# A change to a kernel

A Trainium2 kernel in raw Bass. Each change is traced through the code before it is run; then its result is given, and at the end why.

## The inputs

From the reference program:

~~~python
kernel_name = 'mk_decoder_postln_d2_seqx_r8_c8c1a5'
~~~

The reference program's inputs, by name, type and shape:

~~~text
x: float32 [8, 128, 128]
ctx_768: float32 [8, 120, 96]
L0_attn_W_qkv: float32 [768, 128]
L0_attn_W_proj: float32 [128, 256]
L0_attn_lambda_q1: float32 [8]
L0_attn_lambda_q2: float32 [8]
L0_attn_lambda_k1: float32 [8]
L0_attn_lambda_k2: float32 [8]
L0_xattn_Wq: float32 [128, 128]
L0_xattn_bq: float32 [128]
L0_xattn_Wk: float32 [96, 128]
L0_xattn_bk: float32 [128]
L0_xattn_Wv: float32 [96, 128]
L0_xattn_bv: float32 [128]
L0_ffn_router_w: float32 [128, 8]
L0_ffn_w1: float32 [8, 128, 512]
L0_ffn_w2: float32 [8, 512, 128]
L1_attn_Wqkv: float32 [16, 128, 24]
L1_attn_bqkv: float32 [16, 24]
L1_attn_Wout: float32 [128, 128]
L1_attn_bout: float32 [128]
L1_xattn_w_q: float32 [128, 1024]
L1_xattn_w_kv: float32 [96, 2048]
L1_xattn_w_out: float32 [1024, 128]
L1_xattn_b_out: float32 [128]
L1_ffn_router_w: float32 [128, 16]
L1_ffn_router_b: float32 [16]
L1_ffn_w1: float32 [16, 128, 256]
L1_ffn_b1: float32 [16, 256]
L1_ffn_w2: float32 [16, 256, 128]
L1_ffn_b2: float32 [16, 128]
~~~

## The kernel

This version passes the check below. Parts that the changes do not touch are left out, as marked.

~~~python
from contextlib import ExitStack
import numpy as np
import concourse.bass as bass
from concourse import mybir
F32 = mybir.dt.float32
BF16 = mybir.dt.bfloat16
ALU = mybir.AluOpType
ACT = mybir.ActivationFunctionType
AX = mybir.AxisListType
P = 128
B = 8
T = B * P
# ... lines 13 to 15 left out
NH = 16
# ... lines 17 to 21 left out
E1 = 16
# ... lines 23 to 28 left out
RING = 4
# ... lines 30 to 35 left out
C_EOFF = C_R16 + B * E1
C_SLOT = C_EOFF + B * E0
C_ALL = C_SLOT + E0
def constant_table():
# ... lines 40 to 53 left out
    t[:, C_R16:C_R16 + B * E1] = (np.arange(B * E1) % E1 != 0)[None, :]
# ... lines 55 to 57 left out
class Chain:
# ... lines 59 to 69 left out
    def leave(self, times):
        self.n = self.entered + times * self.stride
def decoder_kernel(nc, d, out):
    with ExitStack() as ctx:
# ... lines 74 to 82 left out
        racc = sb("racc", [P, B, P])
# ... lines 84 to 95 left out
        before = w2a[:].rearrange("p e f n -> p (e f n)")
# ... lines 97 to 101 left out
        rw1, rb1, b2s = sb("rw1", [P, E1]), sb("rb1", [P, E1]), sb("b2s", [E1, P])
# ... lines 103 to 121 left out
        sm = sb("sm", [P, 12, 128])
        smb = sb("smb", [P, 2, B * E0], BF16)
        arena = sb("arena", [P, 14976])
# ... lines 125 to 157 left out
        def bank(n, k=1):
            return ps[:, n, :] if k == 1 else ps[:, n:n + k, :].rearrange("p a b -> p (a b)")
# ... lines 160 to 166 left out
        def early(n, k):
            return isinstance(n, int) and n < k
        def late_head(n, count):
            return isinstance(n, int) and n >= count
# ... lines 171 to 204 left out
        A, D = Heads("a", 0), Heads("d", NH // RING)
        ln_var, ln_rstd, ln_out, ln_tp, ln_xT = (sem("ln_" + n) for n in ("var", "rstd", "out", "tp", "xT"))
# ... lines 207 to 216 left out
        e_w = [sem("e_w0"), sem("e_w1")]
        (e_q, e_k, e_v, e_qc, e_kc, e_vc, e_s, e_max, e_sub, e_exp, e_rz, e_norm, e_pt, e_ptc, e_pv, e_oc, e_zero, e_wo, e_y) = (
            sem("e_" + n) for n in ("q", "k", "v", "qc", "kc", "vc", "s", "max", "sub", "exp", "rz", "norm", "pt", "ptc",
                                    "pv", "oc", "zero", "wo", "y"))
        woE = oT[:, 0:4, :, :].rearrange("p a b c -> p (a b) c")
        g_w1, g_w2 = ([sem(f"g_{n}_{k}") for k in range(2)] for n in ("w1", "w2"))
        g_log, g_sub, g_exp, g_c, g_ct, g_ctc, g_b2, g_up, g_gelu, g_dn, g_acc, g_out = (
# ... lines 224 to 226 left out
        def _(sp):
            def load(dst, src, signal):
                sp.dma_start(dst, src).then_inc(signal, 16)
# ... lines 230 to 246 left out
            for dst, n, w in ((bvD, "bvD", P), (boD, "boD", P), (boE, "boE", P), (rb1, "rb1", E1)):
                load(dst[:], d[n].to_broadcast([P, w]), ld_d)
            def keep(a, n, p, dst):
                sp.wait_ge((a.hi, a.mid, a.lo)[p], n + 1)
                sp.dma_start(dst, part[:, n, p, :]).then_inc(a.kept, 16)
            def load_stacks(a, h, slot, base, count):
                head = PARTS * HD * 2 * T
                sp.dma_start(keys_of[slot][0:ROWS], bass.AP(
                    base, h * head + count * head, [[0, PARTS], [2 * T, PARTS * HD], [1, 2 * T]])).then_inc(a.stack[slot], 16)
                for p in range(PARTS):
                    sp.dma_start(queries_of[slot][p * PARTS * HD:(p + 1) * PARTS * HD], bass.AP(
                        base, h * head + p * HD * 2 * T, [[0, PARTS], [2 * T, HD], [1, 2 * T]])
                    ).then_inc(a.stack[slot], 16)
            def move_maxima(a, made, slot):
                sp.wait_ge(a.mc, made)
                sp.dma_start(queries_of[slot][MROW:MROW + PARTS], mT[:, slot % 2, :]).then_inc(a.mrow[slot], 16)
            def heads(a, count, base):
                sp.wait_ge(a.kept, 16 * (12 if count == NH else 6))
                sp.wait_ge(zeros, 4)
                sp.wait_ge(fixed, 2 if count == NH else 11)
                for h in range(RING):
                    load_stacks(a, h, h, base, count)
                move_maxima(a, 1, 0)
                with sp.Fori(0, count // RING - 1) as i:
                    later = [sp.snap(i * RING + (u + RING)) for u in range(RING)]
                    made = [sp.snap(i * RING + (u + 2)) for u in range(RING)]
                    used = [sp.snap(i * (4 * RING) + 4 * (u + 1)) for u in range(RING)]
                    for u in range(RING):
                        move_maxima(a, made[u], (u + 1) % RING)
                        sp.wait_ge(a.st, used[u])
                        load_stacks(a, later[u], u, base, count)
                for u in range(RING - 1):
                    move_maxima(a, count - RING + u + 2, u + 1)
            for n, p in ((0, 0), (1, 0), (0, 1), (2, 0), (1, 1), (0, 2), (3, 0), (2, 1), (1, 2), (3, 1), (2, 2), (3, 2)):
                t, c = divmod(n, 2)
                keep(A, n, p, bass.AP(
                    stackA, t * NH * PARTS * HD * 2 * T + p * HD * 2 * T + c * T,
                    [[PARTS * HD * 2 * T, NH], [2 * T, HD], [1, T]]))
            heads(A, NH, stackA)
            sp.wait_ge(A.st, 4 * NH)
            load(w1a[:], d["w1a"], ld_f)
            sp.wait_ge(b_pv, 3)
            load(w2a[:], d["w2a"], ld_f)
            for p in range(PARTS):
                for t in range(2):
                    keep(D, t, p, bass.AP(
                        stackD, (t * PAIRS * PARTS + p) * 2 * HD * T, [[PARTS * 2 * HD * T, PAIRS], [T, 2 * HD], [1, T]]))
            heads(D, PAIRS, stackD)
            def weights(pair, slot):
# ... lines 296 to 310 stand in the diff
                sp.dma_start(w1s[:, slot, :], d["w1b"][bass.ds(e, 1), :, :]).then_inc(g_w1[slot], 16)
                sp.dma_start(b1s[:, slot, :], d["b1"][bass.ds(e, 1), :, :]).then_inc(g_w1[slot], 16)
            def down_weights(e, slot):
                sp.dma_start(w2s[:, slot, :, :], d["w2b"][bass.ds(e, 1), :, :, :]).then_inc(g_w2[slot], 16)
            for e in range(2):
                up_weights(e, e)
                down_weights(e, e)
            with sp.Fori(0, E1 // 2 - 1) as i:
                nxt = [sp.snap(i * 2 + (u + 2)) for u in range(2)]
                done = [sp.snap(i * 8 + 4 * (u + 1)) for u in range(2)]
                used = [sp.snap(i * 4 + 2 * (u + 1)) for u in range(2)]
                for u in range(2):
                    sp.wait_ge(g_gelu, done[u])
                    up_weights(nxt[u], u)
                    sp.wait_ge(g_dn, used[u])
                    down_weights(nxt[u], u)
            for half in range(2):
                sp.wait_ge(ln_out, 2 * 5 + half + 1)
                sp.dma_start(out[:, 4 * half:4 * half + 4, :], xres[:, 4 * half:4 * half + 4, :]).then_inc(g_out, 16)
            sp.wait_ge(g_out, 32)
        @block.gpsimd
        def _(pool):
            for n, (tile, value) in enumerate((
                    (stk[MROW:MROW + PARTS, :, :, :], 1.0), (late[MROW:MROW + PARTS, 1], 1.0),
                    (onesb[:], 1.0), (onesf[:], 1.0), (mhalf[:], -0.5), (vB[:, :, P:P + 1], 1.0), (vs[:], 0.0),
                    (vs[:, :, :, :, 16:17], 1.0))):
                nc.gpsimd.memset(tile, value).then_inc(fixed, 1)
                pool.wait_ge(fixed, n + 1)
            pch = Chain(pool, pchain)
            for n in range(4):
                pool.wait_ge(A.mul, n + 1)
                op = ALU.subtract if n % 2 == 0 else ALU.add
                nc.gpsimd.tensor_tensor(rope[:, 2 * n, :], rope[:, 2 * n, :], rope[:, 2 * n + 1, :], op).then_inc(A.full, 1)
            def values(a, h, slot, width):
                if width == 16:
                    return nc.gpsimd.tensor_copy(vs[:, slot, 0, :, 0:16], vall[:, :, bass.ds(h * 16, 16)])
                return nc.gpsimd.tensor_copy(
                    vs[:, slot, :, :, 0:8].rearrange("p c b d -> p b c d"),
                    vall[:, :, bass.ds(h * 16, 16)].rearrange("p b (c d) -> p b c d", c=2))
            def split_maxima(a, n, slot):
                pool.wait_ge(a.max, 4 * n + 4)
                if not early(n, 2):
                    pool.wait_ge(a.mt, n - 1)
                m, parts = negm[:, slot, :], mparts[:, slot]
                pch(nc.gpsimd.tensor_tensor(parts[:, 0, :], m, zero[:], ALU.add))
# ... lines 356 to 358 left out
                pch(nc.gpsimd.tensor_tensor(parts[:, 1, :], mres[:], zero[:], ALU.add))
                pch.wait()
                nc.gpsimd.tensor_tensor(parts[:, 2, :], mres[:], parts[:, 1, :], ALU.subtract).then_inc(a.msplit, 1)
            def add_outputs(a, n, slot):
                pool.wait_ge(a.div, n + 1)
                second = ot[:, slot, B:2 * B, :]
                pch(nc.gpsimd.tensor_tensor(second, second, along(lams[:, 5:6].to_broadcast([P, B]), 16), ALU.mult))
                pch.wait()
                nc.gpsimd.tensor_tensor(oall[:, :, bass.ds(n * 16, 16)], ot[:, slot, 0:B, :], second, ALU.add
                                        ).then_inc(a.norm, 1)
            def heads(a, count, width):
                def step(n, slot):
                    if not late_head(n, count):
                        if not early(n, 2):
                            pool.wait_ge(a.pv, n - 1)
                        values(a, n, slot, width).then_inc(a.vs, 1)
                    if a is A and not early(n, 2):
                        add_outputs(a, n - 2, slot)
                    if not late_head(n + 2, count):
# ... lines 378 to 384 left out
                with pool.Fori(1, count // 2 - 1) as i:
# ... lines 386 to 388 left out
                    pch.leave(count // 2 - 2)
                for n in range(count - 2, count + (2 if a is A else 0)):
                    step(n, n % 2)
            def rsqrt(k, half):
                s = slice(4 * half, 4 * half + 4)
                pool.wait_ge(ln_var, 2 * k + half + 1)
                pch(nc.gpsimd.tensor_scalar(rstd[:, s], mv[:, s, 1], EPS, None, ALU.add))
                pch.wait()
                nc.gpsimd.tensor_tensor(rstd[:, s], rstd[:, s], mhalf[:, s], ALU.pow).then_inc(ln_rstd, 1)
            def add_bias(k, bias):
                pool.wait_ge(ln_xT, 2 * k)
                pool.wait_ge(ln_out, 2 * k)
                nc.gpsimd.tensor_tensor(xres[:], xres[:], over(bias[:], B), ALU.add).then_inc(resb, 1)
# ... lines 402 to 420 left out
            heads(D, PAIRS, 8)
            rsqrt(3, 0)
            rsqrt(3, 1)
            pool.wait_ge(D.lo, 2)
            pool.wait_ge(D.kept, 16 * 6)
# ... lines 426 to 431 left out
            def pair_norm(n, slot):
                for g in range(4):
                    pool.wait_ge(e_rz, n * 4 + g + 1)
                    weights = probs[:, slot, 4 * g:4 * g + 4, 0:L]
                    nc.gpsimd.tensor_tensor(weights, weights, along(rzE[:, slot, 4 * g:4 * g + 4], L), ALU.mult
                                            ).then_inc(e_norm, 1)
            with pool.Fori(0, PAIRS // 2) as i:
# ... lines 439 to 445 left out
        def _(pe):
            mm = nc.tensor.matmul
            def scores(a, n, slot, g, causal):
                if not early(4 * n + g, 2):
# ... lines 450 to 458 left out
            def scores_t(a, n, slot, g, causal):
                if not early(4 * n + g, 2):
# ... lines 461 to 470 left out
            def head_maxima(a, n, slot):
                pe.wait_ge(a.msplit, n + 1)
                if not early(n, 1):
                    pe.wait_ge(a.mc, n)
                mm(maxima_bank[0:PARTS * 16, :], mparts[:, slot % 2].rearrange("p a b -> p (a b)"), identb[:], start=True, stop=True).then_inc(a.mt, 1)
            def head_values(a, n, slot, pair):
                pe.wait_ge(a.vs, n + 1)
                pe.wait_ge(a.exp, 4 * n + 4)
                if not early(n, 2):
                    pe.wait_ge(a.ot, n - 1)
                for tile in range(16):
                    c, b = divmod(tile, B)
                    col = (c * 2 + b // 4) * P
                    last = mm(bank(BANK_O + slot % 2)[32 * (b % 4):32 * (b % 4) + 32, col:col + P],
                              vs[:, slot % 2, c if pair else 0, b, :], probs[:, slot % 2, tile, :], start=True, stop=True)
                last.then_inc(a.pv, 1)
            def head_token(a, n):
                pe.wait_ge(a.ot, n + 1)
                if not early(n, 1):
                    pe.wait_ge(a.div, n)
                for k in range(4):
                    last = nc.tensor.transpose(bank(BANK_M1)[:, k * P:(k + 1) * P], outT[:, k * P:(k + 1) * P], ident)
                last.then_inc(a.to, 1)
            def heads(a, count, pair, causal):
                def step(n, slot, turn):
                    ahead, after_ahead, before = ((slot + k) % RING for k in (1, 2, -1))
                    if not late_head(n + 2, count):
                        pe.wait_ge(a.stack[after_ahead], (a.turns + turn + (slot + 2) // RING) * 64)
                        scores(a, n + 2, after_ahead, 0, causal)
                        scores(a, n + 2, after_ahead, 1, causal)
                    if not late_head(n, count):
# ... lines 502 to 511 stand in the diff
                    if not late_head(n, count):
                        scores_t(a, n, slot, 2, causal)
                        scores_t(a, n, slot, 3, causal)
                    if not early(n, 1):
                        head_token(a, n - 1)
                for h in range(2):
                    pe.wait_ge(a.stack[h], (a.turns + 1) * 64)
                    for g in range(4):
                        scores(a, h, h, g, causal)
                head_maxima(a, 0, 0)
                for n in range(RING):
                    step(n, n, 1)
                if count > 2 * RING:
                    with pe.Fori(1, count // RING - 1) as i:
                        for u in range(RING):
                            step(i * RING + u, u, i + 1)
                for n in range(count - RING, count + 1):
                    step(n, n % RING, n // RING + 1)
            def finish(a, chunks, w):
                pe.wait_ge(a.norm, NH if chunks == 2 else PAIRS)
                per = 4 // chunks
                banks = (BANK_S, BANK_S + 1, BANK_T, BANK_T + 1)
                for g in range(B // per):
                    for k in range(per):
                        for c in range(chunks):
                            o = bank(banks[g])[:, (k * chunks + c) * P:(k * chunks + c + 1) * P]
# ... lines 538 to 553 left out
            def to_feature(k):
                for half in range(2):
                    to_feature_half(k, half)
# ... lines 557 to 586 left out
            to_feature(0)
# ... lines 588 to 611 left out
            to_feature(1)
# ... lines 613 to 632 left out
            for b in range(B):
                last = mm(bank(BANK_T + b // 4)[:, b % 4 * P:(b % 4 + 1) * P],
                          sm[:, 9, b:b + 1].to_broadcast([P, P]), ident, start=True, stop=True)
# ... lines 636 to 652 left out
                                  w2a[:, x, f, :], start=f == 0, stop=f == F0 - 1)
                    last.then_inc(f_dn, 1)
            pe.wait_ge(f_epart, 2)
            pe.wait_ge(f_selT, E0)
            for b in range(B):
                o = bank(BANK_O + b // 4)[:, b % 4 * P:(b % 4 + 1) * P]
                for e in range(E0):
                    for p in range(PARTS):
                        last = mm(o, selT[:, e, b * P:(b + 1) * P], epart[:, p, e, :],
                                  start=e == 0 and p == 0, stop=e == E0 - 1 and p == PARTS - 1)
                if b % 4 == 3:
                    last.then_inc(f_y, 1)
            pe.wait_ge(f_ehi, 2)
            to_feature(2)
            pe.wait_ge(f_r, 2)
            for t in range(2):
                for half in range(2):
                    pe.wait_ge(ln_xT, 4 + half + 1)
                    last = mm(bank(2 + 2 * t + half), wqkD[:, t, :], xT[:, half * HALF:(half + 1) * HALF],
                              start=True, stop=True)
                last.then_inc(D.qk, 1)
            for half in range(2):
                for k in range(4):
                    b = 4 * half + k
                    last = mm(bank(6 + half)[:, k * P:(k + 1) * P], xT[:, b * P:(b + 1) * P], wvD[:], start=True, stop=True)
                last.then_inc(D.vps, 1)
            pe.wait_ge(D.vall, 2)
# ... lines 680 to 697 stand in the diff
                        b = 4 * half + k
# ... lines 699 to 704 stand in the diff
                    pe.wait_ge(e_sub, n * 4 + g - 1)
                for k in range(4):
                    b, j = 2 * g + k // 2, k % 2
                    last = mm(bank(BANK_S + g % 2)[:, k * L:(k + 1) * L], qz[:, slot, b, j, :],
                              kE[:, slot, b * L:(b + 1) * L], start=True, stop=True)
                last.then_inc(e_s, 1)
            def pair_weights(n, slot, g):
                pe.wait_ge(e_norm, n * 4 + g + 1)
                if not early(4 * n + g, 2):
                    pe.wait_ge(e_ptc, n * 4 + g - 1)
                for k in range(4):
                    last = nc.tensor.transpose(bank(BANK_T + g % 2)[0:L, k * P:(k + 1) * P],
                                               probs[:, slot, 4 * g + k, 0:L], ident)
                last.then_inc(e_pt, 1)
            def pair_values(n, slot):
                pe.wait_ge(e_vc, n * 2 + 2)
                for half in range(2):
                    pe.wait_ge(e_ptc, n * 4 + 2 * half + 2)
                    if not early(n, 1):
                        pe.wait_ge(e_oc, n * 2 + half - 1)
                    for b in range(4 * half, 4 * half + 4):
                        for j in range(2):
                            last = mm(bank(BANK_O + half)[64 * j:64 * j + 64, b % 4 * P:(b % 4 + 1) * P],
                                      vE[:, slot, b, 64 * j:64 * j + 64], ptE[:, slot, 2 * b + j, :], start=True, stop=True)
                    last.then_inc(e_pv, 1)
            def pair_step(n, slot, turn, last=False):
                if last:
                    for g in range(4):
                        pair_weights(n, slot, g)
                else:
                    project(n + 1, 1 - slot, turn + slot)
                    for g in range(4):
                        pair_scores(n + 1, 1 - slot, g)
                        if g > 0:
# ... lines 739 to 746 stand in the diff
            pair_step(1, 1, 1)
            with pe.Fori(1, PAIRS // 2 - 1) as i:
                for u in range(2):
                    pair_step(i * 2 + u, u, i + 1)
            pair_step(PAIRS - 2, 0, PAIRS // 2)
            pair_step(PAIRS - 1, 1, PAIRS // 2, last=True)
            pe.wait_ge(e_oc, 2 * PAIRS)
            pe.wait_ge(e_wo, 16)
            for half in range(2):
                for k in range(4):
                    b = 4 * half + k
                    for p in range(PAIRS):
                        last = mm(bank(BANK_O + half)[:, k * P:(k + 1) * P], otall[:, p, b * P:(b + 1) * P], woE[:, p, :],
                                  start=p == 0, stop=p == PAIRS - 1)
                last.then_inc(e_y, 1)
            def up_half(e, slot, turn, half):
                pe.wait_ge(g_w1[slot], turn * 32)
                for f in range(F1):
                    u = F1 * half + f
                    if not early(e, 1):
                        pe.wait_ge(g_gelu, e * 4 + u - 3)
                    mm(bank(BANK_S + u), w1s[:, slot, f * P:(f + 1) * P], xT[:, half * HALF:(half + 1) * HALF],
                       start=True, stop=True).then_inc(g_up, 1)
            def up(e, slot, turn):
                for half in range(2):
                    up_half(e, slot, turn, half)
            def down(e, slot, turn, first=False):
                banks = (BANK_M0, BANK_O)[slot]
                pe.wait_ge(g_w2[slot], turn * 16)
                for half in range(2):
                    pe.wait_ge(g_gelu, e * 4 + 2 * half + 2)
                    if not first:
                        pe.wait_ge(g_acc, e * 2 + half - 1)
                    for k in range(4):
                        b = 4 * half + k
                        for f in range(F1):
                            last = mm(bank(banks + half)[:, k * P:(k + 1) * P], hid1[:, slot, f, b * P:(b + 1) * P],
                                      w2s[:, slot, f, :], start=f == 0, stop=f == F1 - 1)
                    last.then_inc(g_dn, 1)
# ... lines 786 to 789 left out
            for b in range(B):
                last = mm(bank(BANK_O)[:, b * E1:(b + 1) * E1], xT[:, b * P:(b + 1) * P], rw1[:], start=True, stop=True)
# ... lines 792 to 795 left out
            for half in range(2):
                for k in range(4):
                    b = 4 * half + k
                    last = nc.tensor.transpose(bank(BANK_O + half)[0:E1, k * P:(k + 1) * P], sm[:, 11, b * E1:(b + 1) * E1],
# ... lines 800 to 803 left out
            for half in range(2):
                for k in range(4):
                    b = 4 * half + k
                    last = mm(bank(BANK_O + half)[:, k * P:(k + 1) * P], oT[0:E1, b, 0, :], b2s[:], start=True, stop=True)
                last.then_inc(g_b2, 1)
            pe.wait_ge(g_acc, 2)
            down(1, 1, 1, first=True)
            with pe.Fori(1, E1 // 2 - 1) as i:
# ... lines 812 to 814 left out
            up(E1 - 1, 1, E1 // 2)
            down(E1 - 2, 0, E1 // 2)
            down(E1 - 1, 1, E1 // 2)
        @block.scalar
        def _(act):
# ... lines 820 to 828 left out
            def heads(a, count):
                def exponentials(n, slot, g):
                    act.wait_ge(a.st, 4 * n + g + 1)
                    if g == 0 and not early(n, 2):
                        act.wait_ge(a.pv, n - 1)
                    fn(probs[:, slot % 2, 4 * g:4 * g + 4, :], tiles(bank(BANK_T + g % 2), 4, P), ACT.Exp).then_inc(a.exp, 1)
                def copy_maxima(n, slot, moved):
                    act.wait_ge(a.mt, n + 1)
                    if not early(n, 2):
                        act.wait_ge(a.mrow[(slot - 2) % RING], (a.turns + moved) * 16)
                    fn(mT[:, slot % 2, :], maxima_bank[0:PARTS * 16, :], ACT.Copy).then_inc(a.mc, 1)
                def copy_outputs(n, slot):
                    act.wait_ge(a.pv, n + 1)
                    if not early(n, 1):
                        act.wait_ge(a.to, n)
                    fn(outT[:], bank(BANK_O + slot % 2), ACT.Copy).then_inc(a.ot, 1)
                def step(n, slot, turn):
                    if not late_head(n, count):
                        exponentials(n, slot, 0)
                        exponentials(n, slot, 1)
                    if not late_head(n + 1, count):
                        copy_maxima(n + 1, (slot + 1) % RING, turn if slot > 0 else turn - 1)
                    if not early(n, 1):
                        copy_outputs(n - 1, (slot - 1) % RING)
                    if not late_head(n, count):
# ... lines 854 to 858 left out
                if count > 2 * RING:
                    with act.Fori(1, count // RING - 1) as i:
# ... lines 861 to 864 left out
            def finish(a, chunks):
                per = 4 // chunks
                banks = (BANK_S, BANK_S + 1, BANK_T, BANK_T + 1)
                for g in range(B // per):
                    act.wait_ge(a.post, g + 1)
                    o = oT[:, g * per:(g + 1) * per, 0:chunks, :]
                    fn(o, bank(banks[g]).rearrange("p (a b c) -> p a b c", b=chunks, c=P), ACT.Copy).then_inc(a.postc, 1)
# ... lines 872 to 874 left out
            def feature_copies(k):
                for half in range(2):
                    feature_copy(k, half)
# ... lines 878 to 909 left out
            feature_copies(0)
# ... lines 911 to 921 left out
            for half in range(2):
                act.wait_ge(f_rest, half + 1)
                fn(half_of(xpart[:, 1], half), half_of(racc, half), ACT.Copy).then_inc(f_mid, 1)
            act.wait_ge(f_sub, 1)
            fn(sm[:, 1, 0:64], sm[:, 0, 0:64], ACT.Exp).then_inc(f_exp, 1)
            table_of(ACT.Gelu_apprx_tanh)
            act.wait_ge(f_xin, 1)
            for half in range(2):
                fn(xin[:, half * HALF:(half + 1) * HALF], bank(BANK_O + half), ACT.Copy).then_inc(f_xinc, 1)
            for half in range(2):
                act.wait_ge(f_srow, half + 1)
                fn(slotrow[:, half * HALF:(half + 1) * HALF], bank(BANK_T + half), ACT.Copy).then_inc(f_srowc, 1)
            def hi_part(half):
                act.wait_ge(f_dn, 4 * half + 4)
                fn(half_of(epart[:, 0], half), tiles(bank(BANK_M0 + half), 4, P), ACT.Copy).then_inc(f_ehi, 1)
            def mid_part(half):
                act.wait_ge(f_erest, half + 1)
                fn(half_of(epart[:, 1], half), half_of(eout, half), ACT.Copy).then_inc(f_emid, 1)
            for e in range(E0):
                act.wait_ge(f_up, e + 1)
                if e >= 2:
                    act.wait_ge(f_dn, e - 1)
                fn(hid0[:, e % 2, :], bank(BANK_S + e % 2), ACT.Gelu_apprx_tanh).then_inc(f_gelu, 1)
                if e == 5:
                    hi_part(0)
                if e == 6:
                    mid_part(0)
            hi_part(1)
            mid_part(1)
            table_of(ACT.Exp)
            feature_copies(2)
            for n in range(2):
                part_hi(D, n, rope[:, 2 * n, :])
            for n in range(2):
# ... lines 956 to 969 stand in the diff
                for half in range(2):
# ... lines 971 to 976 stand in the diff
                fn(tile, tile, ACT.Exp).then_inc(e_exp, 1)
            def pair_weights(n, slot, g):
                act.wait_ge(e_pt, n * 4 + g + 1)
                if g == 0 and not early(n, 2):
                    act.wait_ge(e_pv, 2 * (n - 1))
                fn(ptE[:, slot, 4 * g:4 * g + 4, :], tiles(bank(BANK_T + g % 2)[0:L, :], 4, P), ACT.Copy).then_inc(e_ptc, 1)
            def pair_outputs(n):
                for half in range(2):
                    act.wait_ge(e_pv, n * 2 + half + 1)
                    fn(otall[:, bass.ds(n, 1), half * HALF:(half + 1) * HALF].rearrange("p a b -> p (a b)"),
                       bank(BANK_O + half), ACT.Copy).then_inc(e_oc, 1)
            def pair_step(n, slot, last=False):
                if last:
                    for g in range(4):
                        pair_weights(n, slot, g)
                else:
                    if not early(n, 1):
                        act.wait_ge(e_pv, 2 * n)
                    copies(n + 1, 1 - slot)
                    pair_exps(n + 1, 1 - slot, 0)
                    pair_exps(n + 1, 1 - slot, 1)
                    pair_weights(n, slot, 0)
                    pair_exps(n + 1, 1 - slot, 2)
                    pair_weights(n, slot, 1)
                    pair_exps(n + 1, 1 - slot, 3)
# ... lines 1002 to 1009 stand in the diff
            pair_step(1, 1)
            with act.Fori(1, PAIRS // 2 - 1) as i:
                for u in range(2):
                    pair_step(i * 2 + u, u)
            pair_step(PAIRS - 2, 0)
            pair_step(PAIRS - 1, 1, last=True)
            feature_copies(4)
            def gelus(e, slot, first=False):
                for half in range(2):
                    for f in range(F1):
                        u = F1 * half + f
                        act.wait_ge(g_up, e * 4 + u + 1)
                        if u == 0 and not first:
                            act.wait_ge(g_dn, e * 2 - 2)
                        fn(hid1[:, slot, f, half * HALF:(half + 1) * HALF], bank(BANK_S + u), ACT.Gelu,
                           bias=b1s[:, slot, f:f + 1]).then_inc(g_gelu, 1)
            for e in range(2):
                act.wait_ge(g_w1[e], 32)
                gelus(e, e, first=True)
                if e == 0:
                    act.wait_ge(g_sub, 1)
                    fn(sm[:, 1, :], sm[:, 0, :], ACT.Exp).then_inc(g_exp, 1)
            for half in range(2):
                act.wait_ge(g_ct, half + 1)
                fn(oT[0:E1, 4 * half:4 * half + 4, 0, :], tiles(bank(BANK_O + half)[0:E1, :], 4, P), ACT.Copy).then_inc(g_ctc, 1)
            with act.Fori(1, E1 // 2) as i:
                for u in range(2):
# ... lines 1037 to 1039 left out
        def _(dve):
            dch = Chain(dve, dchain)
            tt, ts, stt = nc.vector.tensor_tensor, nc.vector.tensor_scalar, nc.vector.scalar_tensor_tensor
            def link(ins):
                dch(ins)
                dch.wait()
            def heads(a, count, finish_head):
                def maxima(n, slot, g):
                    dve.wait_ge(a.s, 4 * n + g + 1)
                    if g == 0 and not early(n, 2):
# ... lines 1050 to 1052 left out
                def step(n, slot):
                    ahead = (slot + 2) % RING
                    if not late_head(n + 2, count):
                        maxima(n + 2, ahead, 0)
                        maxima(n + 2, ahead, 1)
                    if not early(n, 2):
                        finish_head(n - 2, slot % 2)
                    if not late_head(n + 2, count):
                        maxima(n + 2, ahead, 2)
                        maxima(n + 2, ahead, 3)
# ... lines 1063 to 1067 left out
                if count > 2 * RING:
                    with dve.Fori(1, count // RING - 1) as i:
                        dch.enter(i, 1, RING)
                        for u in range(RING):
                            step(i * RING + u, u)
                        dch.leave(count // RING - 2)
                for n in range(count - RING, count + 2):
                    step(n, n % RING)
            def finish_a(n, slot):
                dve.wait_ge(A.to, n + 1)
                if not early(n, 2):
# ... lines 1079 to 1081 left out
                tt(ot[:, slot], o[:, :, 0:16], along(rz[:], 16), ALU.mult).then_inc(A.div, 1)
            def finish_d(n, slot):
                dve.wait_ge(D.to, n + 1)
                o = tiles(bank(BANK_M1), 16, 32)
                link(nc.vector.reciprocal(rz[:], o[:, :, 8]))
                tt(oall[:, :, bass.ds(n * 16, 16)].rearrange("p b (c d) -> p c b d", c=2),
                   o[:, :, 0:8].rearrange("p (c b) d -> p c b d", c=2),
                   along(rz[:], 8).rearrange("p (c b) d -> p c b d", c=2), ALU.mult).then_inc(D.div, 1)
            def ln_stats(k, half):
                s = range(4 * half, 4 * half + 4)
                for b in s:
                    dch(nc.vector.bn_stats(bst[:, b, :], racc[:, b, :]))
                dch.wait()
                for b in s:
                    last = nc.vector.bn_aggr(mv[:, b, :], bst[:, b, :])
                    if b < s[-1]:
                        dch(last)
                last.then_inc(ln_var, 1)
            def ln_apply(k, half):
                s = range(4 * half, 4 * half + 4)
                dve.wait_ge(ln_rstd, 2 * k + half + 1)
                for b in s:
                    last = ts(xres[:, b, :], racc[:, b, :], mv[:, b, 0:1], rstd[:, b:b + 1], ALU.subtract, ALU.mult)
                    if b < s[-1]:
                        dch(last)
# ... lines 1107 to 1112 left out
            def rotary(n, t0, cos, sin):
                mine, other = (t0, t0 + 2) if n % 2 == 0 else (t0 + 2, t0)
                for k, (at, table) in enumerate(((mine, cos), (other, sin))):
                    last = tt(rope[:, 2 * n + k, :].rearrange("p (a b) -> p a b", b=P),
                              bank(at, 2).rearrange("p (a b) -> p a b", b=P), over(con[:, table:table + P], B), ALU.mult)
                    if k == 0:
                        dch(last)
# ... lines 1120 to 1142 left out
            link(tt(lamin[:, 0:2, :], lamin[:, 0:2, :], lamin[:, 2:4, :], ALU.mult))
            nc.vector.tensor_reduce(lams[:, 0:2], lamin[:, 0:2, :], AX.X, ALU.add).then_inc(lam_sum, 1)
            dve.wait_ge(lam_exp, 1)
            link(tt(lams[:, 4:5], lams[:, 3:4], lams[:, 2:3], ALU.subtract))
            link(ts(lams[:, 5:6], lams[:, 4:5], -(0.8 - 0.6), None, ALU.add))
            heads(A, NH, finish_a)
            for half in range(2):
                dve.wait_ge(A.y, half + 1)
                link(tt(half_of(racc, half), tiles(bank(BANK_O + half), 4, P), half_of(xres, half), ALU.add))
# ... lines 1152 to 1154 left out
            for half in range(2):
                dve.wait_ge(b_q, half + 1)
                ts(qB[:, 4 * half:4 * half + 4, :], tiles(bank(BANK_S + half), 4, P), bqB[:, 0:1], float(P) ** -0.5,
                   ALU.add, ALU.mult).then_inc(b_qc, 1)
# ... lines 1159 to 1166 left out
            for g, (lo, hi) in enumerate(((0, 3), (3, 6), (6, 8))):
# ... lines 1168 to 1170 left out
                for b in range(lo, hi):
                    dch(stt(racc[:, b, :], o[:, b - lo, 0:P], rz[:, b:b + 1], xres[:, b, :], ALU.mult, ALU.add))
                if g == 1:
                    dch.wait()
                    ln_stats(1, 0)
            dch.wait()
# ... lines 1177 to 1180 left out
            for half in range(2):
                dve.wait_ge(f_hi, half + 1)
                tt(half_of(racc, half), half_of(xres, half), half_of(xpart[:, 0], half), ALU.subtract).then_inc(f_rest, 1)
            for half in range(2):
                dve.wait_ge(f_mid, half + 1)
                tt(half_of(xpart[:, 2], half), half_of(racc, half), half_of(xpart[:, 1], half), ALU.subtract
                   ).then_inc(f_part, 1)
            def by_token(n):
                return sm[:, n, 0:B * E0].rearrange("p (b e) -> p b e", e=E0)
# ... lines 1190 to 1193 left out
            link(nc.vector.tensor_reduce(sm[:, 5, 0:B], logits, AX.X, ALU.max))
            tt(by_token(0), logits, along(sm[:, 5, 0:B], E0), ALU.subtract).then_inc(f_sub, 1)
            link(tt(by_token(2), logits, along(sm[:, 5, 0:B], E0), ALU.is_equal))
            link(nc.vector.tensor_tensor_scan(sm[:, 3, 0:64], con[:, C_R8:C_R8 + 64], sm[:, 2, 0:64], 0.0, ALU.mult, ALU.add))
            link(stt(by_expert(sm[:, 4, 0:64]), by_token(3), 1.0, by_token(2), ALU.is_equal, ALU.mult))
            link(nc.vector.tensor_tensor_scan(sm[:, 7, 0:64], con[:, C_R8:C_R8 + 64], sm[:, 4, 0:64], 0.0, ALU.mult, ALU.add))
            nc.vector.tensor_copy(smb[:, 0, :], sm[:, 4, 0:64]).then_inc(f_one, 1)
            tt(smb[:, 1, :], sm[:, 7, 0:64], sm[:, 4, 0:64], ALU.subtract).then_inc(f_one, 1)
            dve.wait_ge(f_exp, 1)
            link(nc.vector.tensor_reduce(sm[:, 6, 0:B], by_token(1), AX.X, ALU.add))
            link(nc.vector.reciprocal(sm[:, 6, 0:B], sm[:, 6, 0:B]))
            dve.wait_ge(f_cnt, 1)
            count = bank(BANK_S + 1)[:, 0:64]
            link(tt(sm[:, 7, 0:64], count, sm[:, 4, 0:64], ALU.mult))
            link(nc.vector.tensor_reduce(sm[:, 8, 0:B], by_expert(sm[:, 7, 0:64]), AX.X, ALU.add))
            link(ts(sm[:, 10, 0:B], sm[:, 8, 0:B], float(P), None, ALU.is_le))
            link(tt(sm[:, 7, 0:64], sm[:, 4, 0:64], con[:, C_EOFF:C_EOFF + 64], ALU.mult))
            link(nc.vector.tensor_reduce(sm[:, 9, 0:B], by_expert(sm[:, 7, 0:64]), AX.X, ALU.add))
            link(tt(sm[:, 9, 0:B], sm[:, 9, 0:B], sm[:, 8, 0:B], ALU.add))
            link(tt(sm[:, 9, 0:B], sm[:, 9, 0:B], sm[:, 10, 0:B], ALU.mult))
            ts(sm[:, 9, 0:B], sm[:, 9, 0:B], -1.0, None, ALU.add).then_inc(f_slot, 1)
            dve.wait_ge(f_slot, 1)
            for b in range(B):
                ts(sel[:, b, :], con[:, C_IOTA:C_IOTA + T], sm[:, 9, b:b + 1], None, ALU.is_equal).then_inc(f_sel, 1)
# ... lines 1218 to 1228 left out
            for half in range(2):
                dve.wait_ge(f_y, half + 1)
                for k in range(4):
                    b = 4 * half + k
                    last = stt(racc[:, b, :], bank(BANK_O + half)[:, k * P:(k + 1) * P], sm[:, 6, b:b + 1], xres[:, b, :],
                               ALU.mult, ALU.add)
                    if k < 3:
                        dch(last)
# ... lines 1237 to 1242 left out
            for n in range(2):
                dve.wait_ge(D.qk, n + 1)
                ts(rope[:, 2 * n, :], bank(2 + 2 * n, 2), bqkD[:, n:n + 1], HD ** -0.5 if n == 0 else 1.0,
                   ALU.add, ALU.mult).then_inc(D.full, 1)
            rest_part(D, 0)
            rest_part(D, 1)
            low_part(D, 0)
            low_part(D, 1)
            for half in range(2):
                dve.wait_ge(D.vps, half + 1)
                tt(vall[:, 4 * half:4 * half + 4, 0:P], tiles(bank(6 + half), 4, P), over(bvD[:], 4), ALU.add).then_inc(D.vall, 1)
            heads(D, PAIRS, finish_d)
            dve.wait_ge(resb, 2)
            for half in range(2):
                dve.wait_ge(D.y, half + 1)
                link(tt(half_of(racc, half), tiles(bank(BANK_O + half), 4, P), half_of(xres, half), ALU.add))
# ... lines 1259 to 1261 left out
            def pair(n, slot):
                if not early(n, 2):
# ... lines 1264 to 1272 left out
                for g in range(4):
                    r = rzE[:, slot, 4 * g:4 * g + 4]
                    dve.wait_ge(e_exp, n * 4 + g + 1)
                    link(nc.vector.tensor_reduce(r, probs[:, slot, 4 * g:4 * g + 4, 0:L], AX.X, ALU.add))
# ... lines 1277 to 1279 left out
            with dve.Fori(1, PAIRS // 2) as i:
                dch.enter(i, 1, 2 * 4)
                for u in range(2):
                    pair(i * 2 + u, u)
                dch.leave(PAIRS // 2 - 1)
            dve.wait_ge(resb, 3)
            for half in range(2):
                dve.wait_ge(e_y, half + 1)
                link(tt(half_of(racc, half), tiles(bank(BANK_O + half), 4, P), half_of(xres, half), ALU.add))
                ln_stats(4, half)
            ln_apply(4, 0)
            ln_apply(4, 1)
            def b16(n):
                return sm[:, n, :].rearrange("p (b e) -> p b e", e=E1)
            dve.wait_ge(g_log, 1)
            link(tt(b16(5), tiles(bank(BANK_O), B, E1), over(rb1[:], B), ALU.add))
            top = sm[:, 9, 0:B * 8].rearrange("p (b k) -> p b k", k=8)
            for b in range(B):
                dch(nc.vector.max(top[:, b, :], b16(5)[:, b, :]))
            dch.wait()
            tt(b16(0), b16(5), top[:, :, 0:1].to_broadcast([P, B, E1]), ALU.subtract).then_inc(g_sub, 1)
            fourth = top[:, :, TOPK - 1:TOPK].to_broadcast([P, B, E1])
            dch(tt(b16(2), b16(5), fourth, ALU.is_gt))
            link(tt(b16(3), b16(5), fourth, ALU.is_equal))
            dch(nc.vector.tensor_reduce(sm[:, 6, 0:B], b16(2), AX.X, ALU.add))
            link(nc.vector.tensor_tensor_scan(sm[:, 4, :], con[:, C_R16:C_R16 + B * E1], sm[:, 3, :], 0.0, ALU.mult, ALU.add))
            link(ts(sm[:, 6, 0:B], sm[:, 6, 0:B], -1.0, float(TOPK), ALU.mult, ALU.add))
            link(tt(b16(4), b16(4), along(sm[:, 6, 0:B], E1), ALU.is_le))
            link(tt(b16(3), b16(3), b16(4), ALU.mult))
            link(tt(b16(7), b16(2), b16(3), ALU.add))
            dve.wait_ge(g_exp, 1)
            link(tt(b16(7), b16(7), b16(1), ALU.mult))
            link(nc.vector.tensor_reduce(sm[:, 8, 0:B], b16(7), AX.X, ALU.add))
            link(nc.vector.reciprocal(sm[:, 8, 0:B], sm[:, 8, 0:B]))
            tt(b16(11), b16(7), along(sm[:, 8, 0:B], E1), ALU.mult).then_inc(g_c, 1)
# ... lines 1315 to 1340 stand in the diff
            ln_apply(5, 0)
            ln_apply(5, 1)
def kernel(**inputs):
    import concourse.bacc as bacc
    from concourse.bass_utils import run_bass_kernel_spmd
    a = {k: np.asarray(v) for k, v in inputs.items()}
    wqkv0 = a["L0_attn_W_qkv"]
    w1 = a["L1_attn_Wqkv"]
    bq1 = a["L1_attn_bqkv"]
    def pair_order(w):
        n = w.shape[1]
        return w.reshape(PAIRS, 2, n, HD).transpose(2, 0, 3, 1).reshape(n, P)
    wkv = a["L1_xattn_w_kv"]
    arrays = {
        "con": constant_table(),
        "xT": a["x"].reshape(T, P).T,
        "x": a["x"].transpose(1, 0, 2),
        "ctxT": a["ctx_768"].reshape(B * L, CD).T,
        "wqk0": wqkv0[:4 * P].reshape(4, P, P).transpose(2, 0, 1),
        "wv0": wqkv0[4 * P:].reshape(2, NH, HD, P).transpose(3, 1, 0, 2).reshape(P, 2 * P),
        "wproj0": a["L0_attn_W_proj"].reshape(P, 2, P).transpose(2, 1, 0),
        "lq1": a["L0_attn_lambda_q1"].reshape(1, HD), "lq2": a["L0_attn_lambda_q2"].reshape(1, HD),
        "lk1": a["L0_attn_lambda_k1"].reshape(1, HD), "lk2": a["L0_attn_lambda_k2"].reshape(1, HD),
        "wqB": a["L0_xattn_Wq"], "wkB": a["L0_xattn_Wk"], "wvB": a["L0_xattn_Wv"],
        "bqB": a["L0_xattn_bq"].reshape(P, 1), "bkB": a["L0_xattn_bk"].reshape(P, 1), "bvB": a["L0_xattn_bv"].reshape(1, P),
        "rw0": a["L0_ffn_router_w"],
        "w1a": a["L0_ffn_w1"].transpose(1, 0, 2),
# ... lines 1368 to 1374 left out
        "woE": a["L1_xattn_w_out"].reshape(PAIRS, P, P).transpose(1, 0, 2), "boE": a["L1_xattn_b_out"].reshape(1, P),
        "rw1": a["L1_ffn_router_w"], "rb1": a["L1_ffn_router_b"].reshape(1, E1), "b2s": a["L1_ffn_b2"],
        "w1b": a["L1_ffn_w1"], "b1": a["L1_ffn_b1"].reshape(E1, F1, P).transpose(0, 2, 1),
        "w2b": a["L1_ffn_w2"].reshape(E1, F1, P, P).transpose(0, 2, 1, 3),
# ... lines 1379 to 1389 left out
~~~

## The check

Each version is built for the chip and then run in the instruction-level simulator with its race detector on. The run must end, and the outputs must be finite and agree with the reference within bounds. A version can fail by a data race, a semaphore race, a deadlock, NaN or inf, wrong values, a read of memory that it has not written, or a refusal by the build. The simulator fills memory that was never written with NaN and refuses most reads of bytes that still belong to an earlier tile.

## Change 1, to the kernel above

~~~diff
--- before.py
+++ after.py
@@ -296,15 +296,16 @@
                 for n, name in enumerate(("wqE", "wkE", "wvE")):
                     rows = P if n == 0 else CD
                     sp.dma_start(wE[0:rows, slot, n, :], d[name][0:rows, bass.ds(pair * P, P)]).then_inc(e_w[slot], 16)
-            sp.wait_ge(D.y, 2)
-            sp.dma_start(woE, d["woE"]).then_inc(e_wo, 16)
             sp.wait_ge(D.kept, 16 * 6)
             weights(0, 0)
             weights(1, 1)
+            sp.wait_ge(D.y, 2)
+            sp.dma_start(woE, d["woE"]).then_inc(e_wo, 16)
             with sp.Fori(0, PAIRS // 2 - 1) as i:
                 pair = [sp.snap(i * 2 + (u + 2)) for u in range(2)]
                 projected = [sp.snap(i * 4 + 2 * (u + 1)) for u in range(2)]
                 for u in range(2):
+                    sp.wait_ge(e_q, projected[u])
                     sp.wait_ge(e_v, projected[u])
                     weights(pair[u], u)
             def up_weights(e, slot):
@@ -502,10 +503,10 @@
                         pe.wait_ge(a.mrow[slot], (a.turns + turn) * 16)
                         scores_t(a, n, slot, 0, causal)
                         scores_t(a, n, slot, 1, causal)
+                    if not late_head(n + 1, count):
+                        head_maxima(a, n + 1, ahead)
                     if not early(n, 1):
                         head_values(a, n - 1, before, pair)
-                    if not late_head(n + 1, count):
-                        head_maxima(a, n + 1, ahead)
                     if not late_head(n + 2, count):
                         scores(a, n + 2, after_ahead, 2, causal)
                         scores(a, n + 2, after_ahead, 3, causal)
@@ -680,18 +681,19 @@
             pe.wait_ge(D.full, 2)
             heads(D, PAIRS, pair=True, causal=True)
             finish(D, 1, woD)
-            to_feature(3)
-            def project(n, slot, turn):
-                pe.wait_ge(e_w[slot], turn * 48)
+            def project_queries(n, slot):
                 if not early(n, 1):
                     pe.wait_ge(e_vc, n * 2)
                 for half in range(2):
                     mm(bank(BANK_M0 + half), wE[:, slot, 0, :], xT[:, half * HALF:(half + 1) * HALF],
                        start=True, stop=True).then_inc(e_q, 1)
-                for half in range(2):
-                    pe.wait_ge(e_qc, n * 4 + 2 * half + 2)
+            def project_keys(n, slot):
+                for half in range(2):
+                    if not early(n, 1):
+                        pe.wait_ge(e_qc, n * 4 + 2 * half + 2)
                     mm(bank(BANK_M0 + half)[:, 0:480], wE[0:CD, slot, 1, :], ctxT[:, half * 480:(half + 1) * 480],
                        start=True, stop=True).then_inc(e_k, 1)
+            def project_values(n, slot):
                 for half in range(2):
                     pe.wait_ge(e_kc, n * 2 + half + 1)
                     for k in range(4):
@@ -699,6 +701,11 @@
                         last = mm(bank(BANK_M0 + half)[0:L, k * P:(k + 1) * P], ctxT[:, b * L:(b + 1) * L],
                                   wE[0:CD, slot, 2, :], start=True, stop=True)
                     last.then_inc(e_v, 1)
+            def project(n, slot, turn):
+                pe.wait_ge(e_w[slot], turn * 48)
+                project_queries(n, slot)
+                project_keys(n, slot)
+                project_values(n, slot)
             def pair_scores(n, slot, g):
                 pe.wait_ge(e_kc, n * 2 + (2 if g >= 2 else 1))
                 if not early(4 * n + g, 2):
@@ -739,8 +746,14 @@
                             pair_weights(n, slot, g - 1)
                     pair_weights(n, slot, 3)
                 pair_values(n, slot)
+            pe.wait_ge(e_w[0], 48)
+            project_keys(0, 0)
+            project_values(0, 0)
+            pe.wait_ge(e_vc, 2)
+            to_feature(3)
             pe.wait_ge(ln_xT, 8)
-            project(0, 0, 1)
+            project_queries(0, 0)
+            pe.wait_ge(e_qc, 4)
             for g in range(4):
                 pair_scores(0, 0, g)
             pair_step(0, 0, 1)
@@ -956,14 +969,14 @@
                 part_mid(D, n, rope[:, 2 * n + 1, :])
             heads(D, PAIRS)
             finish(D, 1)
-            feature_copies(3)
-            def copies(n, slot):
+            def copy_queries(n, slot):
                 for half in range(2):
                     act.wait_ge(e_q, n * 2 + half + 1)
                     for j in range(2):
                         fn(qz[64 * j:64 * j + 64, slot, 4 * half:4 * half + 4, j, :],
                            tiles(bank(BANK_M0 + half)[64 * j:64 * j + 64, :], 4, P), ACT.Copy, scale=XD ** -0.5
                            ).then_inc(e_qc, 1)
+            def copy_keys_values(n, slot):
                 for half in range(2):
                     act.wait_ge(e_k, n * 2 + half + 1)
                     fn(kE[:, slot, half * 480:(half + 1) * 480], bank(BANK_M0 + half)[:, 0:480], ACT.Copy).then_inc(e_kc, 1)
@@ -971,6 +984,9 @@
                     act.wait_ge(e_v, n * 2 + half + 1)
                     fn(vE[:, slot, 4 * half:4 * half + 4, :], tiles(bank(BANK_M0 + half)[0:L, :], 4, P),
                        ACT.Copy).then_inc(e_vc, 1)
+            def copies(n, slot):
+                copy_queries(n, slot)
+                copy_keys_values(n, slot)
             def pair_exps(n, slot, g):
                 act.wait_ge(e_sub, n * 4 + g + 1)
                 tile = probs[:, slot, 4 * g:4 * g + 4, 0:L]
@@ -1002,8 +1018,10 @@
                     pair_weights(n, slot, 2)
                     pair_weights(n, slot, 3)
                 pair_outputs(n)
+            copy_keys_values(0, 0)
+            feature_copies(3)
             act.wait_ge(e_zero, 2)
-            copies(0, 0)
+            copy_queries(0, 0)
             for g in range(4):
                 pair_exps(0, 0, g)
             pair_step(0, 0)
@@ -1315,26 +1333,30 @@
             for half in range(2):
                 dve.wait_ge(g_b2, half + 1)
                 tt(half_of(racc, half), tiles(bank(BANK_O + half), 4, P), half_of(xres, half), ALU.add).then_inc(g_acc, 1)
-            def accumulate(e, slot):
+            def accumulate(e, slot, half):
                 banks = (BANK_M0, BANK_O)[slot]
-                for half in range(2):
-                    dve.wait_ge(g_dn, e * 2 + half + 1)
-                    dve.wait_ge(g_acc, e * 2 + half + 1)
-                    for k in range(4):
-                        b = 4 * half + k
-                        last = stt(racc[:, b, :], bank(banks + half)[:, k * P:(k + 1) * P],
-                                   sm[:, 11, bass.ds(b * E1 + e, 1)], racc[:, b, :], ALU.mult, ALU.add)
-                        if k < 3:
-                            dch(last)
-                    last.then_inc(g_acc, 1)
-            accumulate(0, 0)
-            accumulate(1, 1)
-            with dve.Fori(1, E1 // 2) as i:
+                dve.wait_ge(g_dn, e * 2 + half + 1)
+                dve.wait_ge(g_acc, e * 2 + half + 1)
+                for k in range(4):
+                    b = 4 * half + k
+                    last = stt(racc[:, b, :], bank(banks + half)[:, k * P:(k + 1) * P],
+                               sm[:, 11, bass.ds(b * E1 + e, 1)], racc[:, b, :], ALU.mult, ALU.add)
+                    if k < 3:
+                        dch(last)
+                last.then_inc(g_acc, 1)
+            for e in range(2):
+                for half in range(2):
+                    accumulate(e, e, half)
+            with dve.Fori(1, E1 // 2 - 1) as i:
                 dch.enter(i, 1, 12)
                 for u in range(2):
-                    accumulate(i * 2 + u, u)
-                dch.leave(E1 // 2 - 1)
-            for half in range(2):
+                    for half in range(2):
+                        accumulate(i * 2 + u, u, half)
+                dch.leave(E1 // 2 - 2)
+            for half in range(2):
+                accumulate(E1 - 2, 0, half)
+            for half in range(2):
+                accumulate(E1 - 1, 1, half)
                 dve.wait_ge(g_acc, 2 * E1 + half + 1)
                 dch.wait()
                 ln_stats(5, half)
~~~

### Trace

1. The hunks, in order.
 - SP: `weights(0, 0)` and `weights(1, 1)` now come ahead of `sp.wait_ge(D.y, 2)` and the `woE` load. The refill loop gains `sp.wait_ge(e_q, projected[u])`. Touches wE, woE (a view of oT), e_w, e_wo, e_q.
 - PE attention step: `head_maxima(n + 1)` moves ahead of `head_values(n - 1)`. Touches maxima_bank, BANK_O, mt, msplit, mc.
 - PE project: split into queries, keys and values, with an `early(n, 1)` guard on the e_qc wait. Touches BANK_M0 and M0+1, e_q, e_k, e_v.
 - PE start: keys and values of pair 0 run before `to_feature(3)`, queries after it, plus waits on e_vc 2 and e_qc 4.
 - ACT: `copies` is split. `copy_keys_values(0, 0)` runs before `feature_copies(3)` and before the e_zero wait. Touches kE, vE, qz.
 - DVE: `accumulate` takes a half. The loop drops its last trip, which is unrolled around `ln_stats(5, half)`. Touches racc, g_acc, dchain.

2. SP, woE. `woE = oT[:, 0:4, ...]` is still loaded only after D.y reaches 2, which the D output projection signals after reading oT. The next printed writes of oT come in the last FFN. PE waits `e_wo, 16` before reading woE. This closes.

3. SP, wE. Could the early load overwrite bytes still in use? The removed guard is D.y. What remains is `sp.wait_ge(D.kept, 16 * 6)`, which shows that all `part` reads by the keep DMAs are done, and the end of `heads(D)`, whose last `move_maxima` waits for mc 8 if PAIRS is 8. D heads may still be reading stacks and probs at that point. The placement of wE is in left-out lines 125 to 157. The D.kept wait just before `weights` fits a wE laid over the kept parts, but the printed lines do not prove it. This stays a residual risk.

4. SP refill. For i=0, `projected` is 2 and 4. Each pair adds 2 to e_q and 2 to e_v. For pair 0, e_v reaches 2 before the queries run, so e_v alone would let slot 0 be overwritten while `wE[:, 0, 0, :]` is unread. The added e_q wait of 2 covers that. At i=1 the waits are 6 and 8, matching pairs 2 and 3. The last trip follows the same form.

5. PE attention order. Does `head_maxima(n + 1)` before `head_values(n - 1)` make a cycle? It waits msplit n+2 and mc n+1.
 - Pool makes msplit n+2 in its step n-1. That needs max 4(n+1)+4, mt n from `head_maxima(n-1)`, pv n-2, and for A div n-2.
 - Scores of n+1 were all issued in PE step n-1. pv n-2 is `head_values(n-3)` and div n-2 follows `head_token(n-3)`, both issued by PE step n-2.
 - ACT makes mc n+1 in its step n-1, from mt n+1, issued in PE step n-1, and from earlier mrow moves.
 For n=5 that is msplit 7, pv 3, div 3, mc 6, all made from work issued ahead. At n=0 there are no values, and at n=count-1 there are no maxima. There is no cycle.

6. Does anything depend on mt implying pv? Probs are guarded by `act.wait_ge(a.pv, n - 1)`, vs by Pool's pv wait, and outT by pv n+1. The new order issues mt earlier, but mparts reuse waits mt n-1, which is `head_maxima(n-2)`. mT reuse waits mrow. Each buffer has its own wait.

7. PE start, pair 0 keys. `pe.wait_ge(e_w[0], 48)` covers three loads of 16 in slot 0. The bank was last used by D heads: BANK_M1 is read by DVE's finish_d, and maxima_bank by ACT with mc. `finish` waits norm PAIRS, and PE's mrow waits follow mc. ctxT is not written by the change, and its load wait is outside the printed lines. The keys matmul reads wE and ctxT, not xT, so it need not wait for ln_xT.

8. PE bank reuse, pair 0. Keys go into M0, M0+1. Values wait e_kc 1 and 2. Then `pe.wait_ge(e_vc, 2)` holds until both value copies are out. Queries then write the same banks, and `pe.wait_ge(e_qc, 4)` waits for all four query copies (two halves by two j). Pair 1: `project_queries(1)` waits e_vc 2, already met, and by that value alone M0 could still hold queries of pair 0. The e_qc 4 wait earlier on the same queue closes that. `project_keys(1)` waits e_qc 6 and 8. Pair 2 waits e_vc 4, and its order of queries, keys, values is the old one.

9. Scores of pair 0 read qz and kE: e_qc 4 and e_kc 1 or 2 are both waited. For n≥1 the keys' e_qc wait of 4n+4 precedes the scores.

10. Deadlock among PE, ACT and SP at the start. ACT after `finish(D, 1)` waits e_k 1, which PE issues after its own finish and e_w 48, and SP now issues those loads without D.y. ACT then runs kE and vE copies, giving e_vc 2, and PE proceeds to `to_feature(3)`. ACT runs `feature_copies(3)`, then waits e_zero 2 from Pool, then copies queries. Orders match on both sides.

11. ACT, kE and vE before e_zero. e_zero follows the hidden Pool lines 426 to 431. qz is the buffer that needs zeros, since its two copies each fill only 64 partitions of a j plane, and `copy_queries` still waits e_zero. kE and vE are filled whole by the copies, rows 0:L for vE. Any reader in D heads is done, since e_k comes after PE's finish. An overlap of kE with the zeroed region cannot be seen.

12. DVE loop. Stride 12 is two experts by two halves by three chained instructions. `Fori(1, 7)` makes 6 trips, i=1 to 6, experts 2 to 13, and `leave(E1 // 2 - 2)` is 6 trips. Experts 0, 1 and 14, 15 are unrolled, so 16 experts in all.

13. DVE counts. The bias adds give g_acc 2. After experts 0 to 13 it is 30. Expert 14 waits 29 and 30 and leaves 32. Expert 15 half 0 waits 31 and leaves 33, and the wait `2 * E1 + half + 1` is 33. Then `dch.wait()` covers the three chained writes, and `ln_stats(5, 0)` reads racc blocks 0 to 3. Half 1 waits 32, leaves 34, and its wait is 34. PE's `down(15)` waits g_acc 29 and 30, already met. `ln_stats(5, 0)` does not touch the blocks written by half 1, and Pool's rsqrt on half 0 reads other mv blocks. This closes.

14. Weighing. The riskiest new accesses are the early wE loads and the pair 0 bank reuse. The second is closed by the e_vc 2 and e_qc 4 waits, and refill by the e_q wait. The first rests on the hidden layout, where D.kept is the printed guard. No certain fault was found, so a pass is forecast, with a race on wE the main alternative.

Verdict before the run: it passes the check (chance of passing: 83 in 100).

### Result

The version passed the check.

## Why change 1 passed

A near version failed with a data race:

~~~text
RaceCondition: Single-core race (core 0)
READ(arena) without proper synchronization with prior op WRITE(arena) that updates e_w0 to 64, but this READ only waited on e_w0 >= 48. The prior op is SDMA packets on HWDGE queue of SP (qSPDynamicHW) engines 0,1,2,3,4,5,6,7,8,9,10,11,12,13,14,15 (#177 on engine 0).
Prior Instruction I-361 :  SP DMACopy out=[dt.float32@arena_set+14208:[[14976, 128], [1, 128]], R64[SP_bcreg0_lo:SP_bcreg0_hi]] in=[dt.float32@in_wqE_set:R[SP_tmp_359][[1024, 128], [1, 128]], R64[SP_bcreg0_lo:SP_bcreg0_hi]] queue=qSPDynamicHW mode=Copy oob_is_err=True cce_op=AluOpType.bypass single_packet=False ant_dge_precooked=True  update:S[e_w0]+=16
[cut]
~~~

From that version to this one:

~~~diff
--- before.py
+++ after.py
@@ -306,4 +306,5 @@
                 projected = [sp.snap(i * 4 + 2 * (u + 1)) for u in range(2)]
                 for u in range(2):
+                    sp.wait_ge(e_q, projected[u])
                     sp.wait_ge(e_v, projected[u])
                     weights(pair[u], u)
~~~

The easiest place to break was the refill of `wE`. The change runs `project_keys(0, 0)` and `project_values(0, 0)` before `to_feature(3)` and `project_queries(0, 0)`, so for pair 0 the e_v count reaches 2 while the queries matmuls, which read `wE[:, slot, 0, :]`, have still to be issued. Before the change, queries came first on the PE, so `sp.wait_ge(e_v, projected[u])` covered them too. Now it does not; the added `sp.wait_ge(e_q, projected[u])`, with values 2 and 4 on the first trip, holds `weights(pair[u], u)` until both query matmuls have signalled.

The near version lacks only that line. Its message names SP's write from `in_wqE`, the first of the three loads in `weights`, which takes e_w0 from 48 to 64, and a read that "only waited on e_w0 >= 48". The 48 fits `pe.wait_ge(e_w[0], 48)` for pair 0; the reader is not printed, but is very likely `project_queries(0, 0)`, the only reader of the wqE part of slot 0 at that count. The rule, that a write over bytes must be ordered after their pending reads, comes from the message and the code.

The shared banks are held by `pe.wait_ge(e_vc, 2)` and `pe.wait_ge(e_qc, 4)`.

The trace in hindsight. The forecast was right. Step 4 decided it: it saw that e_v reaches 2 before the queries run and that the e_q wait closes this, which the near version's run confirms. Steps 8 and 13 recount correctly: e_vc 2, e_qc 4, then g_acc 33 and 34 before `ln_stats(5, half)`. 

Step 3 and the end of step 11 rested on left-out lines, the placement of `wE` and of the zeroed region. The pass settles for the checker that loading `wE` after D.kept and the waits SP makes in `heads(D)`, without D.y, meets no race, and that the copies ahead of the e_zero wait are ordered. It settles nothing about the chip.

To carry over. When one of several readers of a double-buffered weight slot is moved later in its queue, check that the refill waits for the semaphore of the reader that is now last, not only of the one that used to be.
